# A change to a kernel

A Trainium2 kernel in Tile for eight cores. Each change is traced through the code before it is run; then its result is given, and at the end why.

## The inputs

From the reference program:

~~~python
kernel_name = 'mk_xattn_ffn_d1_seqx_r8_882644'
~~~

The reference program's inputs, by name, type and shape, before any split over the cores:

~~~text
x: bfloat16 [1, 1024, 128]
ctx_768: bfloat16 [1, 6404, 96]
L0_xattn_q_w: bfloat16 [128, 128]
L0_xattn_q_b: bfloat16 [128]
L0_xattn_k_w: bfloat16 [96, 128]
L0_xattn_k_b: bfloat16 [128]
L0_xattn_v_w: bfloat16 [96, 128]
L0_xattn_v_b: bfloat16 [128]
L0_xattn_ln_g: bfloat16 [128]
L0_xattn_ln_b: bfloat16 [128]
L0_xattn_tln_g: bfloat16 [96]
L0_xattn_tln_b: bfloat16 [96]
L0_ffn_norm_w: bfloat16 [128]
L0_ffn_w1: bfloat16 [512, 128]
L0_ffn_w3: bfloat16 [512, 128]
L0_ffn_w2: bfloat16 [128, 512]
L0_ffn_gate_w: bfloat16 [8, 128]
L0_ffn_a1: bfloat16 [8, 16, 128]
L0_ffn_b1: bfloat16 [8, 512, 16]
L0_ffn_a3: bfloat16 [8, 16, 128]
L0_ffn_b3: bfloat16 [8, 512, 16]
L0_ffn_a2: bfloat16 [8, 16, 512]
L0_ffn_b2: bfloat16 [8, 128, 16]
~~~

## The kernel

This version passes the check below.

~~~python
import contextlib
import struct
import concourse.bass as bass
import concourse.tile as tile
from concourse import mybir
F32 = mybir.dt.float32
BF16 = mybir.dt.bfloat16
F16 = mybir.dt.float16
I32 = mybir.dt.int32
ALU = mybir.AluOpType
ACTF = mybir.ActivationFunctionType
PSUM = bass.MemoryType.PSUM
H, DH, D, L, T, E = 16, 8, 128, 96, 128, 8
NT = 50
NL = 10
NO = 5
KW, VW = NO * 128, NO * 144
LOCAL = [(0, 2), (2, 6), (6, 10)]
SHIFT = -16.0
WARM0 = 6
WARM1 = 6
NLAST = 16
LO, HI = 1e-30, 1e25
SH2 = struct.unpack("<f", struct.pack("<I", 0xB800B800))[0]
ONE2 = struct.unpack("<f", struct.pack("<I", 0x3C003C00))[0]
def input_shard_spec():
    ranks = ("core_a", "core_b", "hbm")
    spec = {"x": (None, ranks, None)}
    for nm in ("a1", "b1", "a3", "b3", "a2", "b2"):
        spec["L0_ffn_" + nm] = (ranks, None, None)
    return spec
def kernel(tc, ins, outs):
    with contextlib.ExitStack() as st:
        _body(tc, ins, outs, st)
def _body(tc, ins, outs, st):
    nc = tc.nc
    x, ctx = ins["x"], ins["ctx_768"]
    out = outs[0]
    cpool = st.enter_context(tc.tile_pool(name="const", bufs=1))
    wpool = st.enter_context(tc.tile_pool(name="work", bufs=3))
    ppool = st.enter_context(tc.tile_pool(name="probs", bufs=4))
    def ct(shape, dt, name):
        return cpool.tile(shape, dt, name=name)
    def mm(o, lhsT, rhs, start=True, stop=True, **kw):
        return nc.tensor.matmul(o, lhsT, rhs, start=start, stop=stop, **kw)
    def ts(o, i, s1, s2, op0, op1=None):
        if op1 is None:
            return nc.vector.tensor_scalar(out=o, in0=i, scalar1=s1, scalar2=None, op0=op0)
        return nc.vector.tensor_scalar(out=o, in0=i, scalar1=s1, scalar2=s2, op0=op0, op1=op1)
    st.enter_context(tc.manual_schedule())
    x_sb = ct([T, D], BF16, "x_sb")
    ctx_sb = ct([128, NL, L], BF16, "ctx_sb")
    own_sb = ct([128, NO, L], BF16, "own_sb")
    ctx_v = ctx[0, 0:NL * 128].rearrange("(p j) l -> p j l", p=128)
    rows = ct([1, 6, 128], BF16, "rows")
    wq = ct([D, D], BF16, "wq")
    wk = ct([L, D], BF16, "wk")
    wv = ct([L, D], BF16, "wv")
    def row(eng, i, nm, n):
        eng.dma_start(out=rows[:, i, 0:n], in_=ins[nm][:].unsqueeze(0))
    nc.sync.dma_start(out=x_sb[:], in_=x[0])
    nc.scalar.dma_start(out=ctx_sb[:, 0:6], in_=ctx_v[:, 0:6])
    row(nc.sync, 0, "L0_xattn_ln_g", 128)
    row(nc.scalar, 1, "L0_xattn_ln_b", 128)
    nc.sync.dma_start(out=wk[:], in_=ins["L0_xattn_k_w"][:, :])
    nc.sync.dma_start(out=wq[:], in_=ins["L0_xattn_q_w"][:, :])
    nc.sync.dma_start(out=wv[:], in_=ins["L0_xattn_v_w"][:, :])
    pid = nc.sync.partition_id()
    nc.sync.dma_start(out=own_sb[:], in_=ctx[0, bass.ds(pid * (NO * 128) + NL * 128, NO * 128)].rearrange("(p j) l -> p j l", p=128))
    nc.sync.dma_start(out=ctx_sb[:, 6:10], in_=ctx_v[:, 6:10])
    row(nc.sync, 5, "L0_ffn_norm_w", 128)
    vb_row = ct([1, D], BF16, "vb_row")
    nc.sync.dma_start(out=vb_row[:], in_=ins["L0_xattn_v_b"][:].unsqueeze(0))
    c4 = ct([4, L], BF16, "c4")
    nc.sync.dma_start(out=c4[:], in_=ctx[0, 6400:6404])
    w1 = ct([128, 4, D], BF16, "w1")
    w3 = ct([128, 4, D], BF16, "w3")
    w2 = ct([D, 512], BF16, "w2")
    gw = ct([8, D], BF16, "gw")
    a1 = ct([16, D], BF16, "a1")
    a3 = ct([16, D], BF16, "a3")
    a2 = ct([16, 512], BF16, "a2")
    b1 = ct([128, 4, 16], BF16, "b1")
    b3 = ct([128, 4, 16], BF16, "b3")
    b2 = ct([128, 16], BF16, "b2")
    nc.sync.dma_start(out=w1[:], in_=ins["L0_ffn_w1"][:, :].rearrange("(a p) d -> p a d", p=128))
    nc.sync.dma_start(out=a1[:], in_=ins["L0_ffn_a1"][0])
    nc.sync.dma_start(out=b1[:], in_=ins["L0_ffn_b1"][0].rearrange("(a p) r -> p a r", p=128))
    nc.sync.dma_start(out=gw[:], in_=ins["L0_ffn_gate_w"][:, :])
    nc.sync.dma_start(out=w3[:], in_=ins["L0_ffn_w3"][:, :].rearrange("(a p) d -> p a d", p=128))
    nc.sync.dma_start(out=a3[:], in_=ins["L0_ffn_a3"][0])
    nc.sync.dma_start(out=b3[:], in_=ins["L0_ffn_b3"][0].rearrange("(a p) r -> p a r", p=128))
    nc.sync.dma_start(out=w2[:], in_=ins["L0_ffn_w2"][:, :])
    nc.sync.dma_start(out=a2[:], in_=ins["L0_ffn_a2"][0])
    nc.sync.dma_start(out=b2[:], in_=ins["L0_ffn_b2"][0])
    col = ct([128, 128], F32, "col")
    rowf = ct([128, 1], F32, "rowf")
    rowi = ct([128, 1], I32, "rowi")
    mhalf = ct([128, 8], F32, "mhalf")
    eps2 = ct([128, 1], F32, "eps2")
    ones = ct([128, 128], BF16, "ones")
    zer = ct([128, 512], BF16, "zer")
    warm = ct([128, 1], F32, "warm")
    cT = ct([128, NL, 128], F16, "cT")
    vA = ct([128, NL, H, DH + 1], F16, "vA")
    cTo = ct([128, NO, 128], F16, "cTo")
    vAo = ct([128, NO, H, DH + 1], F16, "vAo")
    cTa = ct([128, 8, KW], F16, "cTa")
    vAa = ct([128, 8, VW], F16, "vAa")
    U = [ct([128, 512], F16, "U%d" % i) for i in range(4)]
    nc.gpsimd.iota(rowf[:], pattern=[[0, 1]], base=0, channel_multiplier=1, allow_small_or_imprecise_dtypes=True)
    nc.gpsimd.iota(col[:], pattern=[[1, 128]], base=0, channel_multiplier=0, allow_small_or_imprecise_dtypes=True)
    nc.gpsimd.iota(rowi[:], pattern=[[0, 1]], base=0, channel_multiplier=1)
    nc.gpsimd.memset(ones[:], 1.0)
    row(nc.gpsimd, 2, "L0_xattn_q_b", 128)
    row(nc.gpsimd, 3, "L0_xattn_tln_g", 96)
    row(nc.gpsimd, 4, "L0_xattn_tln_b", 96)
    nc.gpsimd.memset(mhalf[:], -0.5)
    nc.gpsimd.memset(eps2[:], 1e-11)
    nc.vector.memset(zer[:].bitcast(F32), 0.0)
    nc.vector.memset(warm[:], 0.0)
    nc.scalar.activation(warm[:], warm[:], ACTF.Exp)
    def kT(j):
        if j < NL:
            return cT[:, j]
        r, k = divmod(j - NL, NO)
        return cTa[:, r, k * 128:(k + 1) * 128]
    def vE(j, h):
        if j < NL:
            return vA[:, j, h]
        r, k = divmod(j - NL, NO)
        o = k * 144 + h * 9
        return vAa[:, r, o:o + 9]
    ident = ct([128, 128], BF16, "ident")
    identh = ct([128, 128], F16, "identh")
    ts(identh[:], col[:], rowf[:], None, ALU.is_equal)
    ts(ident[:], col[:], rowf[:], None, ALU.is_equal)
    sh = ct([128, 3], I32, "sh")
    ts(sh[:, 0:1], rowi[:], 3, 3, ALU.logical_shift_right, ALU.bitwise_and)
    ts(sh[:, 1:2], rowi[:], 4, None, ALU.logical_shift_right)
    ts(sh[:, 2:3], rowi[:], 3, None, ALU.logical_shift_right)
    shf = ct([128, 3], F32, "shf")
    nc.vector.tensor_copy(out=shf[:], in_=sh[:])
    mask4 = ct([128, 4], F32, "mask4")
    ts(mask4[:], col[:, 0:4], shf[:, 0:1], None, ALU.is_equal)
    s_st = contextlib.ExitStack()
    psA = s_st.enter_context(tc.tile_pool(name="psA", bufs=1, space=PSUM))
    up = contextlib.ExitStack()
    ps0 = up.enter_context(tc.tile_pool(name="ps0", bufs=1, space=PSUM))
    pools = {}
    def newS():
        return pools["S"].tile([128, 1536], F32, name="S")
    def newM():
        return pools["M"].tile([128, 512], F32, name="m")
    ACC = {}
    def new_acc(pool):
        ACC[0] = pool.tile([128, 512], F32, name="acc")
        mm(ACC[0][:, 0:144], zer[:, 0:128], zer[:, 0:144], start=True, stop=False, skip_group_check=True)
    new_acc(psA)
    def stats_dve(src, n, eps_mul, eps_add, tag):
        s6 = wpool.tile([128, 6], F32, name="s6" + tag)
        mv = wpool.tile([128, 2], F32, name="mv" + tag)
        ve = wpool.tile([128, 1], F32, name="ve" + tag)
        r = wpool.tile([128, 1], F32, name="r" + tag)
        nc.vector.bn_stats(out=s6[0:n], in_=src)
        nc.vector.bn_aggr(out=mv[0:n], in_=s6[0:n])
        nc.gpsimd.tensor_scalar(out=ve[0:n], in0=mv[0:n, 1:2], scalar1=eps_mul, scalar2=eps_add, op0=ALU.mult, op1=ALU.add)
        nc.gpsimd.tensor_tensor(out=r[0:n], in0=ve[0:n], in1=mhalf[0:n, 0:1], op=ALU.pow)
        return mv, r
    GST = {}
    PREP = {g: (ctx_sb[:, a:b], cT[:, a:b], vA[:, a:b], b - a) for g, (a, b) in enumerate(LOCAL)}
    PREP["own"] = (own_sb[:], cTo[:], vAo[:], NO)
    def g_stats(g, part=None):
        src, _, _, n = PREP[g]
        if part in (None, 0):
            s6 = wpool.tile([128, NO, 6], F32, name="s6g")
            mv = wpool.tile([128, NO, 2], F32, name="mvg")
            r = wpool.tile([128, NO], F32, name="rg")
            GST[g] = (mv, r, s6)
        mv, r, s6 = GST[g]
        for k in range(n) if part is None else (range(0, n // 2), range(n // 2, n), ())[part]:
            nc.vector.bn_stats(out=s6[:, k], in_=src[:, k])
        if part in (None, 2):
            ve = wpool.tile([128, NO], F32, name="veg")
            for k in range(n):
                nc.vector.bn_aggr(out=mv[:, k], in_=s6[:, k])
            nc.gpsimd.tensor_scalar(out=ve[:, 0:n], in0=mv[:, 0:n, 1], scalar1=1e-5, scalar2=None, op0=ALU.add)
            nc.gpsimd.tensor_tensor(out=r[:, 0:n], in0=ve[:, 0:n], in1=mhalf[:, 0:n], op=ALU.pow)
    def g_norm(g):
        src, _, _, n = PREP[g]
        mv, r, _ = GST[g]
        cn = wpool.tile([128, NO, L], F16, name="cn")
        for k in range(n):
            ts(cn[:, k], src[:, k], mv[:, k, 0:1], r[:, k:k + 1], ALU.subtract, ALU.mult)
        GST[g] = cn
    def g_T(g, p1=None):
        _, dst, _, n = PREP[g]
        cn = GST[g]
        act = p1 is not None
        p1 = p1 or newM()
        p1b = p1[:].bitcast(F16)
        for k in range(n):
            nc.tensor.transpose(p1b[0:L, k * 128:(k + 1) * 128], cn[:, k], identh[:])
        o, i = dst[0:L].rearrange("p j n -> p (j n)"), p1b[0:L, 0:n * 128]
        if act:
            nc.scalar.activation(o, i, ACTF.Identity, bias=cols[0:L, 4:5], scale=cols[0:L, 3:4])
        else:
            ts(o, i, cols[0:L, 3:4], cols[0:L, 4:5], ALU.mult, ALU.add)
    def g_V(g, a=0, b=None):
        _, cTg, dst, n = PREP[g]
        b = n if b is None else b
        p3 = newM()
        for k in range(a, b):
            mm(p3[:, (k - a) * 128:(k - a + 1) * 128], cTg[0:L, k], wv[:])
        nc.vector.tensor_copy(out=dst[:, a:b, :, 0:DH], in_=p3[:, 0:(b - a) * 128].rearrange("p (j h d) -> p j h d", j=b - a, h=H))
    mvx, rx = stats_dve(x_sb[:], 128, 1.0 + 1e-5, 1e-10, "x")
    g_stats(0)
    p0 = [ps0.tile([128, 512], F32, name="p0_%d" % i) for i in range(7)]
    pT, pG, pTT, pus = p0[0], p0[1], p0[2], p0[3:7]
    pcol = pTT[:, 500:508]
    pTh = pT[:].bitcast(F16)
    def fill(p, n, w=128):
        for k in range(n):
            mm(p[:, 0:w], zer[:, 0:128], zer[:, 0:w])
    fill(pus[0], WARM0, 512)
    fill(pus[0], 2)
    cols = ct([128, 6], F32, "cols")
    def pc(i, n):
        mm(pcol[0:n, i:i + 1], rows[:, i, 0:n], ones[0:1, 0:1])
    wkm = ct([128, 4, L], BF16, "wkm")
    xn = ct([T, D], F16, "xn")
    xnT = ct([D, T], F16, "xnT")
    qT = ct([128, 128], F16, "qT")
    isq = float(1.0 / (8.0 ** 0.5))
    wkp = pG[:].bitcast(BF16)[:, 512:512 + L]
    nc.tensor.transpose(wkp, wk[:], ident[0:L, 0:L])
    pc(0, 128)
    pc(1, 128)
    for j in range(4):
        nc.scalar.activation(wkm[:, j], wkp, ACTF.Copy, scale=mask4[:, j:j + 1])
    ts(xn[:], x_sb[:], mvx[:, 0:1], rx[:], ALU.subtract, ALU.mult)
    fill(pus[0], 1)
    nc.tensor.transpose(pTh[:, 0:128], xn[:], identh[:])
    nc.vector.tensor_copy(out=cols[:, 0:2], in_=pcol[:, 0:2])
    g_stats(1, 0)
    pc(2, 128)
    ts(xnT[:], pTh[:, 0:128], cols[:, 0:1], cols[:, 1:2], ALU.mult, ALU.add)
    ts(cols[:, 2:3], pcol[:, 2:3], isq, None, ALU.mult)
    fill(pus[0], 4)
    mm(pT[:, 128:256], wq[:], xnT[:])
    nc.scalar.activation(qT[:], pT[:, 128:256], ACTF.Identity, bias=cols[:, 2:3], scale=isq)
    pc(3, 96)
    pc(4, 96)
    g_norm(0)
    nc.vector.tensor_copy(out=cols[0:L, 3:5], in_=pcol[0:L, 3:5])
    for i in range(4):
        nc.gpsimd.memset(U[i][96:128].bitcast(F32), SH2)
    nc.gpsimd.memset(cT[96:128, 0:6].bitcast(F32), ONE2)
    fill(pus[0], 1)
    g_T(0, pTT)
    for j in range(4):
        for i in range(4):
            pu = pT if i == 0 and j >= 2 else pus[i]
            mm(pu[0:L, j * 128:(j + 1) * 128], wkm[32 * i:32 * i + 32, j], qT[32 * i:32 * i + 32])
    fill(pG, 7)
    g_stats(1, 1)
    g_stats(1, 2)
    nc.vector.tensor_copy(out=U[0][0:L, 0:256], in_=pus[0][0:L, 0:256])
    nc.scalar.copy(out=U[0][0:L, 256:512], in_=pT[0:L, 256:512])
    nc.vector.tensor_copy(out=U[1][0:L], in_=pus[1][0:L])
    nc.scalar.copy(out=U[2][0:L], in_=pus[2][0:L])
    nc.vector.tensor_copy(out=U[3][0:L], in_=pus[3][0:L])
    up.close()
    pools["S"] = s_st.enter_context(tc.tile_pool(name="psS", bufs=2, space=PSUM, reuse_waits="tile"))
    pools["M"] = s_st.enter_context(tc.tile_pool(name="psM", bufs=1, space=PSUM, reuse_waits="tile"))
    nc.gpsimd.memset(vA[:, :, :, DH:DH + 1], 1.0)
    nc.gpsimd.memset(cT[96:128, 6:NL].bitcast(F32), ONE2)
    nc.gpsimd.memset(cTo[96:128].bitcast(F32), ONE2)
    nc.gpsimd.memset(vAo[:, :, :, DH:DH + 1], 1.0)
    units = [(j, i) for j in range(NT - NLAST) for i in range(4)] + [(j, i) for i in range(4) for j in range(NT - NLAST, NT)]
    blocks = [units[0:1], units[1:2], units[2:3], units[3:5]] + [units[k:k + 3] for k in range(5, 200, 3)]
    PS = {}
    PR = {}
    def QK(b):
        ps = newS()
        for u, (j, i) in enumerate(blocks[b]):
            mm(ps[:, u * 512:(u + 1) * 512], kT(j), U[i][:])
        PS[b] = ps
    def EXP(b):
        n = len(blocks[b])
        pr = ppool.tile([128, 1536], BF16, name="pr")
        nc.scalar.activation(pr[:, 0:n * 512], PS[b][:, 0:n * 512], ACTF.Exp)
        PR[b] = pr
    def AV(b):
        pr = PR[b]
        for u, (j, i) in enumerate(blocks[b]):
            for hh in range(4):
                h = i * 4 + hh
                mm(ACC[0][:, h * 9:h * 9 + 9], pr[:, (u * 4 + hh) * 128:(u * 4 + hh + 1) * 128], vE(j, h), start=False, stop=False, skip_group_check=True)
    L4 = {}
    c4T = ct([128, 4], F16, "c4T")
    def l4a():
        L4["s"] = stats_dve(c4[:], 4, 1.0, 1e-5, "c4")
        m4s = wpool.tile([64, 1], I32, name="m4s")
        m4f = wpool.tile([64, 1], F32, name="m4f")
        m4 = wpool.tile([64, H], BF16, name="m4")
        maskh = wpool.tile([128, H], BF16, name="maskh")
        ts(m4s[:], rowi[0:64], 2, None, ALU.logical_shift_right)
        nc.vector.tensor_copy(out=m4f[:], in_=m4s[:])
        ts(m4[:], col[0:64, 0:16], m4f[:], None, ALU.is_equal)
        ts(maskh[:], col[:, 0:16], shf[:, 2:3], None, ALU.is_equal)
        L4["m4"], L4["maskh"] = m4, maskh
    def l4b():
        mv, r = L4["s"]
        cn = wpool.tile([4, L], F16, name="cn4")
        ts(cn[:], c4[:], mv[0:4, 0:1], r[0:4], ALU.subtract, ALU.mult)
        p1 = newM()
        p1b = p1[:].bitcast(F16)
        nc.tensor.transpose(p1b[0:L, 0:4], cn[:], identh[0:4, 0:4])
        nc.vector.memset(c4T[96:128], 1.0)
        ts(c4T[0:L], p1b[0:L, 0:4], cols[0:L, 3:4], cols[0:L, 4:5], ALU.mult, ALU.add)
        cr = wpool.tile([L, H, 4], F16, name="cr4")
        nc.vector.tensor_copy(out=cr[:], in_=c4T[0:L].unsqueeze(1).to_broadcast([L, H, 4]))
        L4["cr"] = cr
    def l4c():
        cr = L4["cr"][:].rearrange("p h n -> p (h n)")
        p = newM()
        mm(p[:, 0:64], wk[:], cr)
        mm(p[0:64, 128:256], cr, wv[:])
        k4 = wpool.tile([D, H, 4], F16, name="k4")
        nc.vector.tensor_tensor(out=k4[:], in0=p[:, 0:64].rearrange("p (h n) -> p h n", h=H), in1=L4["maskh"][:].unsqueeze(2).to_broadcast([128, H, 4]), op=ALU.mult)
        v4 = wpool.tile([64, H, 9], F16, name="v4")
        m4 = L4["m4"]
        nc.vector.tensor_tensor(out=v4[:, :, 0:8], in0=p[0:64, 128:256].rearrange("p (h d) -> p h d", h=H), in1=m4[:].unsqueeze(2).to_broadcast([64, H, 8]), op=ALU.mult)
        nc.vector.tensor_copy(out=v4[:, :, 8], in_=m4[:])
        L4["k4"], L4["v4"] = k4, v4
    shc = ct([128, 1], F32, "shc")
    def l4d():
        p = newM()
        mm(p[0:64, 0:128], L4["k4"][:].rearrange("p h n -> p (h n)"), qT[:])
        pr = wpool.tile([64, 128], BF16, name="pr4")
        nc.scalar.activation(pr[:], p[0:64, 0:128], ACTF.Exp, bias=shc[0:64])
        mm(ACC[0][:, 0:144], pr[:], L4["v4"][:].rearrange("p h d -> p (h d)"), start=False, stop=False, skip_group_check=True)
    wo = ct([128, 3, 512], BF16, "wo")
    wa = ct([128, 8, 3, 512], BF16, "wa")
    gT = ct([D, 8], F32, "gT")
    xb = ct([T, D], F32, "xb")
    identf = ct([128, 128], F32, "identf")
    bT = ct([16, 3, 512], BF16, "bT")
    def f_xb():
        nc.vector.tensor_copy(out=identf[:], in_=ident[:])
        p = newM()
        mm(p[:, 0:128], ones[0:1, 0:128], vb_row[:])
        nc.vector.tensor_add(out=xb[:], in0=p[:, 0:128], in1=x_sb[:])
    def f_gate():
        p = newM()
        pb = p[:].bitcast(BF16)
        mm(p[:, 256:257], rows[:, 5], ones[0:1, 0:1])
        nc.tensor.transpose(pb[:, 0:8], gw[:], ident[0:8, 0:8])
        nc.vector.tensor_copy(out=cols[:, 5:6], in_=p[:, 256:257])
        ts(gT[:], pb[:, 0:8], cols[:, 5:6], None, ALU.mult)
    def f_bT(i, b):
        def go():
            p = newM()
            pb = p[:].bitcast(BF16)
            for k in range(4):
                nc.tensor.transpose(pb[0:16, k * 128:(k + 1) * 128], b[:, k], ident[:])
            ts(bT[:, i], pb[0:16, 0:512], 2.0, None, ALU.mult)
        return go
    def f_b2T():
        p = newM()
        pb = p[:].bitcast(BF16)
        nc.tensor.transpose(pb[0:16, 0:128], b2[:], ident[:])
        ts(bT[:, 2, 0:128], pb[0:16, 0:128], 2.0, None, ALU.mult)
    def pieces(piece, evac):
        box = []
        def go(k):
            def run():
                if k == 0:
                    box.append(newM())
                piece(box[0], k)
                if k == 3:
                    evac(box[0])
            return run
        return [go(k) for k in range(4)]
    def f_W(i, w, a):
        def piece(p, k):
            o = p[:, k * 128:(k + 1) * 128]
            mm(o, a[:], bT[:, i, k * 128:(k + 1) * 128], start=True, stop=False)
            mm(o, w[:, k], ident[:], start=False, stop=True)
        return pieces(piece, lambda p: ts(wo[:, i], p[:], cols[:, 5:6], None, ALU.mult))
    def f_W2():
        def piece(p, k):
            o = p[:, k * 128:(k + 1) * 128]
            mm(o, a2[:, k * 128:(k + 1) * 128], bT[:, 2, 0:128], start=True, stop=False)
            mm(o, w2[:, k * 128:(k + 1) * 128], ident[:], start=False, stop=True)
        return pieces(piece, lambda p: nc.vector.tensor_copy(out=wo[:, 2], in_=p[:]))
    ranks = [list(range(8))]
    def share(dst, src):
        with tc.collective(replica_groups=ranks, shared_outs=[dst], sems=1) as cc:
            (recv,) = cc.sems
            inc = cc.remote_dma_broadcast_einops(dst, src, remote_sem=recv, repeat="R p f -> S p R f")
            cc.wait_inc(recv, inc, acquire=[dst])
    def f_share():
        share(wa[:].rearrange("p r i f -> p r (i f)"), wo[:].rearrange("p i f -> p (i f)"))
    rec = ct([128, H], F32, "rec")
    x2 = ct([T, D], F32, "x2")
    s6f = ct([T, 4, 6], F32, "s6f")
    xh = ct([T, D], F32, "xh")
    xhT = ct([D, T], BF16, "xhT")
    xhTf = ct([D, T], F32, "xhTf")
    mine = ct([T, D], BF16, "mine")
    flag = ct([1, 1], I32, "flag")
    every = ct([T, 8, D], BF16, "every")
    FLAG = {}
    f_st = contextlib.ExitStack()
    def normalise(g):
        a3 = ACC[0][:, 36 * g:36 * g + 36].rearrange("p (h d) -> p h d", h=4)
        rg = rec[:, 4 * g:4 * g + 4]
        xg = x2[:, 32 * g:32 * g + 32]
        nc.vector.reciprocal(out=rg, in_=a3[:, :, 8])
        nc.vector.tensor_tensor(out=xg.rearrange("p (h d) -> p h d", h=4), in0=a3[:, :, 0:8], in1=rg.unsqueeze(2).to_broadcast([128, 4, 8]), op=ALU.mult)
        nc.vector.tensor_add(out=xg, in0=xg, in1=xb[:, 32 * g:32 * g + 32])
        nc.vector.bn_stats(out=s6f[:, g], in_=xg)
    def finish(att, check=True):
        mv = wpool.tile([128, 2], F32, name="mvf")
        sd = wpool.tile([128, 1], F32, name="sdf")
        r2 = wpool.tile([128, 1], F32, name="rf")
        nc.vector.bn_aggr(out=mv[:], in_=s6f[:].rearrange("p g s -> p (g s)"))
        nc.scalar.activation(sd[:], mv[:, 1:2], ACTF.Sqrt, bias=eps2[:], scale=1.0 + 1e-6)
        nc.vector.reciprocal(out=r2[:], in_=sd[:])
        ts(xh[:], x2[:], mv[:, 0:1], r2[:], ALU.subtract, ALU.mult)
        nc.scalar.activation(warm[:], sd[:], ACTF.Silu)
        att.close()
        if check:
            FLAG["cc"] = f_st.enter_context(tc.collective(replica_groups=ranks, shared_outs=[every[:]], sems=1))
        ps = contextlib.ExitStack()
        psT = ps.enter_context(tc.tile_pool(name="psT", bufs=1, space=PSUM, reuse_waits="tile"))
        px = psT.tile([128, 512], F32, name="px")
        if check:
            for k in range(WARM1):
                mm(px[:], zer[:, 0:128], zer[:])
            g1 = wpool.tile([128, H], F32, name="g1")
            g2 = wpool.tile([128, H], F32, name="g2")
            good = wpool.tile([128, H], F32, name="good")
            nc.gpsimd.tensor_scalar(out=g1[:], in0=rec[:], scalar1=LO, scalar2=None, op0=ALU.is_ge)
            nc.gpsimd.tensor_scalar(out=g2[:], in0=rec[:], scalar1=HI, scalar2=None, op0=ALU.is_le)
            nc.gpsimd.tensor_tensor(out=good[:], in0=g1[:], in1=g2[:], op=ALU.mult)
            gs = wpool.tile([1, 1], F32, name="gs")
            nc.gpsimd.tensor_reduce(out=gs[:], in_=good[:], axis=mybir.AxisListType.XYZWC, op=ALU.add)
            nc.gpsimd.tensor_copy(out=flag[:], in_=gs[:])
        nc.tensor.transpose(px[:, 0:128], xh[:], identf[:])
        nc.vector.tensor_copy(out=xhT[:], in_=px[:, 0:128])
        nc.scalar.copy(out=xhTf[:], in_=px[:, 0:128])
        SG, P1, P3, AC, PO = {}, {}, {}, {}, {}
        def H1(e):
            ph = psT.tile([128, 512], F32, name="h1", bufs=2)
            for k in range(4):
                mm(ph[:, k * 128:(k + 1) * 128], wa[:, e, 0, k * 128:(k + 1) * 128], xhT[:])
            P1[e] = ph
            SG[e] = wpool.tile([128, 512], BF16, name="sg")
            AC[e] = wpool.tile([128, 512], BF16, name="ac")
        def H3(e):
            p3 = psT.tile([128, 512], F32, name="h3", bufs=3)
            for k in range(4):
                mm(p3[:, k * 128:(k + 1) * 128], wa[:, e, 1, k * 128:(k + 1) * 128], xhT[:])
            P3[e] = p3
        def SILU(e, a=0, b=512):
            nc.scalar.activation(SG[e][:, a:b], P1[e][:, a:b], ACTF.Silu)
        def MUL(e, a=0, b=512):
            nc.vector.tensor_tensor(out=AC[e][:, a:b], in0=SG[e][:, a:b], in1=P3[e][:, a:b], op=ALU.mult)
        def po(e):
            return PO[e][:, 0:128]
        def O(e, ks=range(4)):
            if ks[0] == 0:
                PO[e] = px if e % 3 == 2 else psT.tile([128, 512], F32, name="po", bufs=2)
            for k in ks:
                mm(po(e), AC[e][:, k * 128:(k + 1) * 128], wa[:, e, 2, k * 128:(k + 1) * 128], start=(k == 0), stop=(k == 3))
        def ADD(e):
            if e < 6:
                sc = wpool.tile([T, D], F32, name="sc")
                nc.scalar.activation(sc[:], po(e), ACTF.Copy, scale=wn[:, e:e + 1])
                nc.gpsimd.tensor_add(out=x2[:], in0=x2[:], in1=sc[:])
            else:
                o = x2 if e == 6 or not check else mine
                nc.vector.scalar_tensor_tensor(out=o[:], in0=po(e), scalar=wn[:, e:e + 1], in1=x2[:], op0=ALU.mult, op1=ALU.add)
                if o is x2 and e == 7:
                    nc.scalar.copy(out=mine[:], in_=x2[:])
        mx = wpool.tile([128, 8], F32, name="mx")
        nb = wpool.tile([128, 1], F32, name="nb")
        mk = wpool.tile([128, 8], F32, name="mk")
        th = wpool.tile([128, 8], F32, name="th")
        lg = wpool.tile([128, 8], F32, name="lg")
        wn = wpool.tile([128, 8], F32, name="wn")
        for e in range(8):
            H1(e)
            if e < 7:
                SILU(e)
            else:
                ADD(4)
                SILU(e, 0, 256)
                O(5)
                ADD(5)
                SILU(e, 256, 512)
            H3(e)
            if e == 0:
                mm(px[:, 128:136], xhTf[:], gT[:])
            if e == 0:
                nc.vector.max(out=mx[:], in_=px[:, 128:136])
                nc.vector.tensor_copy(out=lg[:], in_=px[:, 128:136])
                ts(nb[:], mx[:, 0:1], mx[:, 1:2], -0.5, ALU.add, ALU.mult)
            if e != 1 and e < 7:
                MUL(e)
            if e == 1:
                nc.scalar.activation(th[:], lg[:], ACTF.Tanh, bias=nb[:])
                ts(mk[:], lg[:], mx[:, 1:2], 0.5, ALU.is_ge, ALU.mult)
                nc.vector.scalar_tensor_tensor(out=wn[:], in0=th[:], scalar=1.0, in1=mk[:], op0=ALU.add, op1=ALU.mult)
                MUL(1)
            if 2 <= e < 7:
                O(e - 2)
            if 3 <= e < 7:
                ADD(e - 3)
        MUL(7, 0, 256)
        O(6)
        MUL(7, 256, 512)
        O(7, (0, 1))
        O(7, (2, 3))
        if check:
            FLAG[0] = nc.values_load(flag[:], min_val=0, max_val=T * H)
        ADD(6)
        ADD(7)
        ps.close()
    def redo():
        r_st = contextlib.ExitStack()
        psA = r_st.enter_context(tc.tile_pool(name="rA", bufs=1, space=PSUM))
        pools["S"] = r_st.enter_context(tc.tile_pool(name="rS", bufs=2, space=PSUM))
        pools["M"] = r_st.enter_context(tc.tile_pool(name="rM", bufs=1, space=PSUM))
        new_acc(psA)
        for i in range(4):
            nc.vector.memset(U[i][96:128], 0.0)
        pm = ct([128, H, 5], F32, "pm")
        for h in range(H):
            for g in range(5):
                ps = newS()
                js = range(g * 12, min(g * 12 + 12, NT))
                u = U[h // 4][:, (h % 4) * 128:(h % 4 + 1) * 128]
                for k, j in enumerate(js):
                    mm(ps[:, k * 128:(k + 1) * 128], u, kT(j))
                n = len(js) * 128
                if g == 4:
                    mm(ps[:, n:n + 4], u, c4T[:])
                    n += 4
                nc.vector.reduce_max(out=pm[:, h, g:g + 1], in_=ps[:, 0:n], axis=mybir.AxisListType.X)
        s32 = ct([128, H], F32, "s32")
        nc.vector.reduce_max(out=s32[:], in_=pm[:], axis=mybir.AxisListType.X)
        ts(s32[:], s32[:], -1.0 / 32.0, None, ALU.mult)
        for h in range(H):
            sb = wpool.tile([128, 128], F32, name="sb")
            nc.vector.tensor_copy(out=sb[:], in_=s32[:, h:h + 1].to_broadcast([128, 128]))
            p = newM()
            mm(p[:, 0:128], sb[:], identf[:])
            nc.vector.tensor_copy(out=U[h // 4][96:128, (h % 4) * 128:(h % 4 + 1) * 128], in_=p[96:128, 0:128])
        for b in range(len(blocks)):
            QK(b)
            EXP(b)
            AV(b)
        v4 = ct([4, H, 9], F16, "v4x")
        p = newM()
        mm(p[0:4, 0:128], c4T[0:L], wv[:])
        nc.vector.memset(v4[:, :, 8:9], 1.0)
        nc.vector.tensor_copy(out=v4[:, :, 0:8], in_=p[0:4, 0:128].rearrange("p (h d) -> p h d", h=H))
        for i in range(4):
            p = newM()
            mm(p[0:4, :], c4T[:], U[i][:])
            pr = ppool.tile([128, 1536], BF16, name="pr")
            nc.scalar.activation(pr[0:4, 0:512], p[0:4, :], ACTF.Exp)
            for hh in range(4):
                h = i * 4 + hh
                mm(ACC[0][:, h * 9:h * 9 + 9], pr[0:4, hh * 128:(hh + 1) * 128], v4[:, h], start=False, stop=False, skip_group_check=True)
        for g in range(4):
            normalise(g)
        finish(r_st, check=False)
    QK(0)
    EXP(0)
    QK(1)
    EXP(1)
    g_norm(1)
    g_V(0)
    nc.vector.memset(shc[:], SHIFT)
    kv = contextlib.ExitStack()
    kvc = kv.enter_context(tc.collective(replica_groups=ranks, shared_outs=[cTa[:], vAa[:]], sems=2))
    def sh_c():
        inc = kvc.remote_dma_broadcast_einops(cTa[:], cTo[:].rearrange("p j n -> p (j n)"), remote_sem=kvc.sems[0], repeat="R p f -> S p R f")
        kvc.wait_inc(kvc.sems[0], inc, acquire=[cTa[:]])
    def sh_v():
        inc = kvc.remote_dma_broadcast_einops(vAa[:], vAo[:].rearrange("p j h d -> p (j h d)"), remote_sem=kvc.sems[1], repeat="R p f -> S p R f")
        kvc.wait_inc(kvc.sems[1], inc, acquire=[vAa[:]])
        kv.close()
    NB = len(blocks)
    plan = [[] for _ in range(NB)]
    early = {
        1: [lambda: g_T(1), lambda: g_stats("own")],
        3: [lambda: g_V(1), lambda: g_stats(2)],
        4: [lambda: g_norm("own")],
        5: [lambda: g_norm(2)],
        6: [lambda: g_T("own"), sh_c],
        7: [lambda: g_T(2)],
        8: [lambda: g_V(2)],
        9: [lambda: g_V("own", 0, 4)],
        10: [lambda: g_V("own", 4, 5), sh_v],
    }
    for k, fs in early.items():
        plan[k] += fs
    late = [l4a, l4b, f_xb, f_gate, l4c, f_bT(0, b1), l4d, f_bT(1, b3), f_b2T]
    for i, w, a in ((0, w1, a1), (1, w3, a3)):
        late += f_W(i, w, a)
    late += f_W2() + [f_share]
    for k, f in enumerate(late):
        plan[14 + 2 * k].append(f)
    last = {}
    for g in range(4):
        blk = max(k for k, us in enumerate(blocks) for u in us if u[1] == g)
        last.setdefault(blk, []).append(g)
    for b in range(NB):
        if b + 2 < NB:
            QK(b + 2)
        for f in plan[b]:
            f()
        if b:
            AV(b - 1)
        if b + 2 == NB:
            pw = newM()
            for k in range(3):
                mm(pw[:], zer[:, 0:128], zer[:])
        if b + 2 < NB:
            EXP(b + 2)
        for g in last.get(b - 1, ()):
            normalise(g)
    AV(NB - 1)
    normalise(3)
    nc.scalar.activation(warm[:], warm[:], ACTF.Sqrt)
    finish(s_st)
    with tc.If(FLAG[0] != T * H):
        redo()
    cc = FLAG["cc"]
    (recv,) = cc.sems
    inc = cc.remote_dma_broadcast_einops(every[:], mine[:], remote_sem=recv, repeat="R (q s) f -> S (R q) s f", sizes={"s": 8})
    cc.wait_inc(recv, inc, acquire=[every[:]])
    f_st.close()
    nc.sync.dma_start(out=out[0].rearrange("(p s) d -> p s d", p=128), in_=every[:])
~~~

## The check

Each version is built for the chip and then run in the instruction-level simulator with its race detector on. The run must end, and the outputs must be finite and agree with the reference within bounds. A version can fail by a data race, a semaphore race, a deadlock, NaN or inf, wrong values, a read of memory that it has not written, or a refusal by the build. The simulator fills memory that was never written with NaN and refuses most reads of bytes that still belong to an earlier tile. Tile gives a tile its slot at its first write; tiles of one tag take their slots in the order in which the code first writes them, while other ready work may be reordered; a deadlock over slots is found when the kernel is built.

## Change 1, to the kernel above

~~~diff
--- before.py
+++ after.py
@@ -433,7 +433,7 @@
         nc.scalar.activation(warm[:], sd[:], ACTF.Silu)
         att.close()
         if check:
-            FLAG["cc"] = f_st.enter_context(tc.collective(replica_groups=ranks, shared_outs=[every[:]], sems=1))
+            FLAG["cc"] = f_st.enter_context(tc.collective(replica_groups=ranks, shared_outs=[every[:]], sems=2))
         ps = contextlib.ExitStack()
         psT = ps.enter_context(tc.tile_pool(name="psT", bufs=1, space=PSUM, reuse_waits="tile"))
         px = psT.tile([128, 512], F32, name="px")
@@ -643,8 +643,11 @@
     with tc.If(FLAG[0] != T * H):
         redo()
     cc = FLAG["cc"]
-    (recv,) = cc.sems
-    inc = cc.remote_dma_broadcast_einops(every[:], mine[:], remote_sem=recv, repeat="R (q s) f -> S (R q) s f", sizes={"s": 8})
-    cc.wait_inc(recv, inc, acquire=[every[:]])
+    half = [slice(0, 64), slice(64, 128)]
+    incs = [cc.remote_dma_broadcast_einops(every[hs], mine[hs], remote_sem=cc.sems[h], repeat="R (q s) f -> S (R q) s f", sizes={"s": 8}) for h, hs in enumerate(half)]
+    out_v = out[0].rearrange("(r h q s) d -> h r q (s d)", r=8, h=2, s=8)
+    for h, hs in enumerate(half):
+        cc.wait_inc(cc.sems[h], incs[h], acquire=[every[hs]])
     f_st.close()
-    nc.sync.dma_start(out=out[0].rearrange("(p s) d -> p s d", p=128), in_=every[:])
+    for h, hs in enumerate(half):
+        (nc.sync, nc.scalar)[h].dma_start(out=out_v[h], in_=every[hs].rearrange("(r q) s d -> r q (s d)", r=8))
~~~

### Trace

1. The diff, hunk by hunk.
 - `tc.collective(... sems=1)` becomes `sems=2`: two semaphores in `cc.sems` for the collective that shares `every`.
 - `(recv,) = cc.sems` goes, and `half` names partitions 0:64 and 64:128.
 - One broadcast of `mine` into `every` becomes two, on partition halves, with `cc.sems[0]` and `cc.sems[1]`.
 - `out_v` is a new DRAM view of `out[0]`.
 - One `wait_inc` with `acquire=[every[:]]` becomes two, acquiring `every[0:64]` and `every[64:128]`.
 - One output DMA on sync becomes two, on sync and scalar, with `every[hs].rearrange("(r q) s d -> r q (s d)", r=8)` as source. No pool tag, PSUM bank or tile shape changes.

2. Semaphores. Could one wait be met by the other half's increments? Broadcast 0 carries `remote_sem=cc.sems[0]`, broadcast 1 carries `cc.sems[1]`, and wait `h` takes `incs[h]` on `cc.sems[h]`. The increments do not mix, so two transfers in flight do not share a counter. The Trainium skill's DMA page warns of exactly such sharing when two DMAs fill one count; here each in-flight transfer has its own. The `kv` collective uses the same two-semaphore form, `kvc.sems[0]` and `kvc.sems[1]`. It is closed in `sh_v`, well before `finish`. Closed by the index `h` being the same in send and wait.

3. Lifetime of the collective. `FLAG["cc"]` is entered on `f_st` in `finish(s_st)`, and `redo()` calls `finish(r_st, check=False)`, so it is not entered twice. `f_st.close()` still comes after both waits. No other line unpacks `cc.sems` as a one-element tuple: the line `(recv,) = cc.sems` is removed, while `share` unpacks its own collective with `sems=1`. This closes.

4. Send indices. Before: `mine` is [128, 128], `(q s)` with s=8 gives q=16, and partition R*16+q of `every` gets rows R*128+q*8+s. After: `mine[0:64]` gives q=8, and `(R q)` is 64, which matches `every[0:64]`. Rank 0, h=0 fills partitions 0..7; rank 3, h=0 fills 24..31; rank 7, h=1 fills 64+56..64+63, that is 120..127. The two halves cover all 128 partitions once, with no overlap between ranks. Partition h*64+r*8+q, column s, therefore holds local row h*64+q*8+s of rank r.

5. Writers of `mine`. Is the upper half ready when broadcast 1 goes? `ADD(7)` writes all of `mine` through `scalar_tensor_tensor`, or `nc.scalar.copy(out=mine[:], in_=x2[:])` writes it in the redo. Both are full-tile writes that precede the broadcasts in the text, and Tile's dependencies order the reads behind them. Both halves are sources only. No unwritten byte is sent.

6. DRAM view. `"(r h q s) d -> h r q (s d)"` with r=8, h=2, s=8 on 1024 rows leaves q=8. Element [h][r][q] starts at row r*128+h*64+q*8 and spans 8 rows of 128, which is 1024 contiguous elements. First: h=0, r=0, q=0 gives row 0. Middle: h=0, r=4, q=3 gives row 536. Last: h=1, r=7, q=7 gives 896+64+56=1016, through row 1023. Against step 4 the intended rows agree, so the index arithmetic is right as a logical mapping. Each output row is named once, so the two output DMAs do not overlap.

7. Output source. The question is how the chip reads `every[hs].rearrange("(r q) s d -> r q (s d)", r=8)`. One partition row of `every` is 8*128 bf16, that is 1024 elements or 2048 bytes. The split of partitions gives dim 0 with step 8 rows and count 8, dim 1 with step 1 row and count 8, and then [1, 1024]. Dim 1 is not the leading dimension, yet it steps a whole partition.

8. Can the pair `r q` fold back into one 64-partition dimension? By strides alone the SBUF side could: 8 times 1 row equals the step of r. On the DRAM side r steps 128*128=16384 elements while 8 steps of q cover 8*1024=8192, so the two DRAM dimensions cannot merge. A DMA that keeps both sides at equal dimensions must keep r and q apart. The printed lines show no step that folds only the SBUF side.

9. The rule for such an operand. The Trainium skill's DMA page states that the descriptor generator takes the partition from dim 0 only and applies later steps inside that partition's row, so a non-leading dimension that steps partitions is mis-addressed. It asks for blocking by separate DMAs or on the DRAM side. Its exemption is a destination walked through a shape register, and this is a plain source. Taken literally, r=0 would read partition 0 at byte offsets 0, 2048, ..., 14336. Only the first 2048 belong to `every`; the other seven runs lie past the tile's row.

10. Other partition splits in the code, for contrast. The removed output line reads `in_=every[:]`, with partitions only in dim 0 and the blocking on the DRAM side as `"(p s) d -> p s d"`. The views `wo[:].rearrange("p i f -> p (i f)")` and `cTo[:].rearrange("p j n -> p (j n)")` touch free dimensions only. `"R (q s) f -> S (R q) s f"` is an argument to the broadcast helper, whose lowering is not printed; both the old and new lines use it. The new output DMA is the only plain `dma_start` with SBUF partitions over two dimensions.

11. Ordering of the output DMAs. Each reads only its own half, acquired by `wait_inc` for that half; the scalar DMA therefore starts after the second acquire. Both queues may issue plain copies. bf16 to `out` keeps the same dtype pair as the removed line. No race arises here.

12. Weighing. Semaphores, coverage, writers and DRAM rows all close. What does not close is the source operand of step 7, identical on every schedule and every core. A flat reading of the pattern would give right results, and that is the way to a pass. Under the hardware rule the operand is not allowed. The earliest place it can be met is the build, as an illegal partition step in a DMA operand; failing a check there, it would show as reads outside `every`, then as wrong rows. Whether the builder tests this is not printed, so the forecast of a refusal carries real doubt.

Verdict before the run: the build refuses it (chance of passing: 40 in 100).

### Result

The version read memory that it had not written, or went out of bounds.

~~~text
concourse.bass_interp.WorkerFailure: Worker process crashed during simulation: 1 (exit code 1), 2 (exit code 1), 3 (exit code 1), 4 (exit code 1), 5 (exit code 1), 6 (exit code 1), 7 (exit code 1)
Worker 1 raised ValueError: every_340: access pattern [[8192, 8], [1, 8192]] at element offset 0, with 2-byte elements, spans bytes [0, 16384) of each partition, counted from the tensor's first byte there, but the tensor's bytes there are [0, 2048). On trn2 a run past the end does not wrap into the next partition: it lands on whatever is allocated after the tensor in the same one. Keep the access inside the tensor, or allocate one tensor that covers the whole range
(The other workers' errors are in this exception's `raised`, and on stderr.)
~~~

## Trying a fix

Step 9 found this fault. The message merges the q and (s d) dimensions of `every[hs]` into [1, 8192], giving 16384 bytes against 2048. The DRAM side keeps r and q apart; here each r gets its own DMA with its eight partitions in dim 0.

~~~diff
--- before.py
+++ after.py
@@ -651,3 +651,4 @@
     f_st.close()
     for h, hs in enumerate(half):
-        (nc.sync, nc.scalar)[h].dma_start(out=out_v[h], in_=every[hs].rearrange("(r q) s d -> r q (s d)", r=8))
+        for r in range(8):
+            (nc.sync, nc.scalar)[h].dma_start(out=out_v[h, r], in_=every[h * 64 + r * 8:h * 64 + r * 8 + 8].rearrange("q s d -> q (s d)"))
~~~

Each source is now eight partitions by 1024 elements, 2048 bytes per partition, inside `every`. The sixteen DMAs name partitions h*64+r*8 to +7 and rows r*128+h*64 to +63, so all 1024 rows are written once. The new risk is the number of small DMAs. The broadcasts into `every[hs]`, whose lowering is not printed, could also hide a second fault; the two separate semaphores make a race unlikely. Chance of passing: 83 in 100.

The patched version passed the check.

The passing run confirms that eight-partition sources end the overrun and that the halves, the waits and the output rows agree with the reference; the patched version was not run on a chip. The patch cures the fault and adds no order. Both broadcasts, semaphores and output queues stay. It gives up one output DMA per half for eight, each naming only eight partitions.

## Why change 1 failed

Only dim 0 of an SBUF operand of a DMA selects partitions, except in a destination walked through a shape register; later steps run inside the partition's row. A chip would send wrong bytes to the output: the Trainium skill's DMA page says such a pattern builds, runs and mis-addresses, and that bytes past the end come from whatever is allocated next. The removed line was protected by `in_=every[:]`, with partitions in dim 0 only.

The trace in hindsight. Steps 7 to 9 reached the cause. Step 12 went wrong for this operand: "The earliest place it can be met is the build, as an illegal partition step in a DMA operand", but here q and (s d) merged into [1, 8192], a run past the tile's row. The verdict took that refusal as the outcome, with no printed line that supports it for this operand. The page cited in step 9 says that the form builds and runs, names a refusal only for the plain transposed form, and says of a pattern past its tensor's end that it too builds and runs. Following step 9's own arithmetic gives a read outside `every`, which is what the simulator reported. The 40 for passing was also too high, since step 9 had already found every run but the first outside the tile. Step 8's conclusion that r and q stay apart agrees with the message, which keeps r as a dimension of its own. The first run stopped at this read; the patched version passed with the broadcasts, the waits and `out_v` unchanged, which agrees with steps 2 to 6 and 11.

To carry over. When a change splits the partition axis of an SBUF operand of a DMA with `rearrange`, and the operand is not a destination walked through a shape register, compute the bytes per partition that the later dimensions span and compare them with the tile's row; where those dimensions merge into one run, as here, an overrun is an out-of-bounds access, which the DMA page says the build lets through.
